# New distribution of the left-over patch-embedding steps over the attention cycles, with reordered transposes, evacuations and loads on four engines

A Trainium2 kernel in raw Bass, reviewed for correctness before it was run.

## The reference

~~~python
import numpy as np
import jax
import jax.numpy as jnp
def _softmax(x, axis=-1):
    return jax.nn.softmax(x, axis=axis)
def _gelu(x):
    return jax.nn.gelu(x, approximate=True)
def _silu(x):
    return jax.nn.silu(x)
def _sigmoid(x):
    return jax.nn.sigmoid(x)
def _layernorm(x, axis=-1, eps=1e-05):
    m = jnp.mean(x, axis=axis, keepdims=True)
    v = jnp.var(x, axis=axis, keepdims=True)
    return (x - m) / jnp.sqrt(v + eps)
def _scatter_add(tgt, idx, src, axis=0):
    return tgt.at[idx].add(src)
def _segment_sum(src, seg, n):
    return jax.ops.segment_sum(src, seg, n)
kernel_name = 'mk_audio_tower_d1_tok_audfeat512_r4_428c8b'
def setup_inputs(seed: int=0):
    np.random.seed(seed)
    _w = jnp.asarray
    def _rec_inputs():
        import jax
        import jax.numpy as jnp
        _rk = jax.random.key(seed)
        x = 7.22013e-05 + 1.00017 * jax.random.normal(jax.random.fold_in(_rk, 1), (16, 512, 128), jnp.float32)
        return x
    x = _rec_inputs()
    def _L0_tok_setup():
        import jax, jax.numpy as jnp
        import numpy as np
        PATCH_SIZES = [8, 16, 32]
        STRIDE_RATIO = 0.5
        CTX = 512
        NUM_FEATURES = 128
        D_MODEL = 128
        BATCH = 32
        def _n_patches(p):
            s = max(1, int(p * STRIDE_RATIO))
            return (CTX - p) // s + 1
        def _extract_patches(x, patch_size, stride):
            n = (x.shape[1] - patch_size) // stride + 1
            idx = jnp.arange(n)[:, None] * stride + jnp.arange(patch_size)[None, :]
            w = x[:, idx, :]
            return w.reshape(x.shape[0], n, patch_size * x.shape[2])
        def _forward(x, W0, b0, pos0, W1, b1, pos1, W2, b2, pos2, scale_emb):
            params = [(W0, b0, pos0), (W1, b1, pos1), (W2, b2, pos2)]
            outs = []
            for i, (p, (W, b, pos)) in enumerate(zip(PATCH_SIZES, params)):
                s = max(1, int(p * STRIDE_RATIO))
                pt = _extract_patches(x, p, s)
                y = jnp.einsum('bnk,dk->bnd', pt, W) + b
                n = pt.shape[1]
                y = y + pos[:, :n, :] + scale_emb[i]
                outs.append(y)
            return jnp.concatenate(outs, axis=1)
        key = jax.random.key(seed)
        ks = jax.random.split(key, 12)
        inp = {'x': jax.random.normal(ks[0], (BATCH, CTX, NUM_FEATURES), dtype=jnp.float32)}
        for i, p in enumerate(PATCH_SIZES):
            k_in = p * NUM_FEATURES
            n = _n_patches(p)
            inp[f'W{i}'] = jax.random.normal(ks[1 + 3 * i], (D_MODEL, k_in), dtype=jnp.float32) / np.sqrt(k_in)
            inp[f'b{i}'] = jax.random.normal(ks[2 + 3 * i], (D_MODEL,), dtype=jnp.float32) / np.sqrt(k_in)
            inp[f'pos{i}'] = 0.02 * jax.random.normal(ks[3 + 3 * i], (1, n, D_MODEL), dtype=jnp.float32)
        inp['scale_emb'] = jax.random.normal(ks[10], (len(PATCH_SIZES), D_MODEL), dtype=jnp.float32)
        return inp
    _L0_tok_all = _L0_tok_setup()
    _L0_tok_in = {k: v for k, v in _L0_tok_all.items() if k in ('W0', 'b0', 'pos0', 'W1', 'b1', 'pos1', 'W2', 'b2', 'pos2', 'scale_emb')}
    del _L0_tok_all
    def _L0_attn_setup():
        import jax, jax.numpy as jnp
        import numpy as np
        from math import sqrt
        key = jax.random.key(seed)
        k1, k2, k3, k4 = jax.random.split(key, 4)
        bs, N, D, H = (2, 1024, 128, 8)
        z = jax.random.normal(k1, (bs, N, D), dtype=jnp.float32)
        w_qkv = jax.random.normal(k2, (3 * D, D), dtype=jnp.float32) * (1.0 / sqrt(D))
        w_agg = jax.random.normal(k3, (D, D), dtype=jnp.float32) * (1.0 / sqrt(D))
        b_agg = jax.random.normal(k4, (D,), dtype=jnp.float32) * 0.01
        return {'z': z, 'w_qkv': w_qkv, 'w_agg': w_agg, 'b_agg': b_agg}
    _L0_attn_all = _L0_attn_setup()
    _L0_attn_in = {k: v for k, v in _L0_attn_all.items() if k in ('w_qkv', 'w_agg', 'b_agg')}
    del _L0_attn_all
    def _L0_ffn_setup():
        import jax, jax.numpy as jnp
        import numpy as np
        NUM_EXPERTS = 8
        TOP_K = 2
        key = jax.random.key(seed)
        k0, k1, k2, k3, k4 = jax.random.split(key, 5)
        sl, bs, hs, ffn = (512, 2, 128, 512)
        T = sl * bs
        x = jax.random.normal(k0, (sl, bs, hs), jnp.float32)
        expert_weights = jax.random.uniform(k1, (T, TOP_K), jnp.float32)
        expert_indices = jax.random.randint(k2, (T, TOP_K), 0, NUM_EXPERTS)
        w1 = jax.random.normal(k3, (NUM_EXPERTS, hs, ffn), jnp.float32) * hs ** (-0.5)
        w2 = jax.random.normal(k4, (NUM_EXPERTS, ffn, hs), jnp.float32) * ffn ** (-0.5)
        return dict(x=x, expert_weights=expert_weights, expert_indices=expert_indices, w1=w1, w2=w2)
    _L0_ffn_all = _L0_ffn_setup()
    _L0_ffn_in = {k: v for k, v in _L0_ffn_all.items() if k in ('expert_weights', 'expert_indices', 'w1', 'w2')}
    del _L0_ffn_all
    return {'x': x, 'L0_tok_W0': _L0_tok_in['W0'], 'L0_tok_b0': _L0_tok_in['b0'], 'L0_tok_pos0': _L0_tok_in['pos0'], 'L0_tok_W1': _L0_tok_in['W1'], 'L0_tok_b1': _L0_tok_in['b1'], 'L0_tok_pos1': _L0_tok_in['pos1'], 'L0_tok_W2': _L0_tok_in['W2'], 'L0_tok_b2': _L0_tok_in['b2'], 'L0_tok_pos2': _L0_tok_in['pos2'], 'L0_tok_scale_emb': _L0_tok_in['scale_emb'], 'L0_attn_w_qkv': _L0_attn_in['w_qkv'], 'L0_attn_w_agg': _L0_attn_in['w_agg'], 'L0_attn_b_agg': _L0_attn_in['b_agg'], 'L0_ffn_expert_weights': _L0_ffn_in['expert_weights'], 'L0_ffn_expert_indices': _L0_ffn_in['expert_indices'], 'L0_ffn_w1': _L0_ffn_in['w1'], 'L0_ffn_w2': _L0_ffn_in['w2']}
def reference(x, L0_tok_W0, L0_tok_b0, L0_tok_pos0, L0_tok_W1, L0_tok_b1, L0_tok_pos1, L0_tok_W2, L0_tok_b2, L0_tok_pos2, L0_tok_scale_emb, L0_attn_w_qkv, L0_attn_w_agg, L0_attn_b_agg, L0_ffn_expert_weights, L0_ffn_expert_indices, L0_ffn_w1, L0_ffn_w2):
    import jax
    import jax.numpy as jnp
    def _L0_tok_ref(x, W0, b0, pos0, W1, b1, pos1, W2, b2, pos2, scale_emb):
        import jax, jax.numpy as jnp
        import numpy as np
        PATCH_SIZES = [8, 16, 32]
        STRIDE_RATIO = 0.5
        CTX = 512
        NUM_FEATURES = 128
        D_MODEL = 128
        BATCH = 32
        def _n_patches(p):
            s = max(1, int(p * STRIDE_RATIO))
            return (CTX - p) // s + 1
        def _extract_patches(x, patch_size, stride):
            n = (x.shape[1] - patch_size) // stride + 1
            idx = jnp.arange(n)[:, None] * stride + jnp.arange(patch_size)[None, :]
            w = x[:, idx, :]
            return w.reshape(x.shape[0], n, patch_size * x.shape[2])
        def _forward(x, W0, b0, pos0, W1, b1, pos1, W2, b2, pos2, scale_emb):
            params = [(W0, b0, pos0), (W1, b1, pos1), (W2, b2, pos2)]
            outs = []
            for i, (p, (W, b, pos)) in enumerate(zip(PATCH_SIZES, params)):
                s = max(1, int(p * STRIDE_RATIO))
                pt = _extract_patches(x, p, s)
                y = jnp.einsum('bnk,dk->bnd', pt, W) + b
                n = pt.shape[1]
                y = y + pos[:, :n, :] + scale_emb[i]
                outs.append(y)
            return jnp.concatenate(outs, axis=1)
        return _forward(x, W0, b0, pos0, W1, b1, pos1, W2, b2, pos2, scale_emb)
    def _L0_attn_ref(z, w_qkv, w_agg, b_agg):
        import jax, jax.numpy as jnp
        import numpy as np
        from math import sqrt
        bs, N, D = z.shape
        H = 8
        Dh = D // H
        qkv = jnp.einsum('bnd,ed->bne', z, w_qkv).reshape(bs, N, 3, H, Dh)
        q, k, v = jnp.moveaxis(qkv, 2, 0)
        q = q.transpose(0, 2, 1, 3)
        k = k.transpose(0, 2, 1, 3)
        v = v.transpose(0, 2, 1, 3)
        scores = jnp.einsum('bhnd,bhmd->bhnm', q, k) / sqrt(Dh)
        attn = jax.nn.softmax(scores, axis=-1)
        sa = jnp.einsum('bhnm,bhmd->bhnd', attn, v)
        sa = sa.transpose(0, 2, 1, 3).reshape(bs, N, H * Dh)
        out = jnp.einsum('bnd,ed->bne', sa, w_agg) + b_agg
        return out
    def _L0_ffn_ref(x, expert_weights, expert_indices, w1, w2):
        import jax, jax.numpy as jnp
        import numpy as np
        NUM_EXPERTS = 8
        TOP_K = 2
        in_shape = x.shape
        hs = in_shape[-1]
        x_flat = x.reshape(-1, hs)
        T = x_flat.shape[0]
        flat_ids = expert_indices.reshape(-1)
        order = jnp.argsort(flat_ids)
        bin_ids = flat_ids[order]
        token_ids = order // TOP_K
        xg = x_flat[token_ids]
        y = jnp.zeros_like(xg)
        for e in range(NUM_EXPERTS):
            h = jax.nn.gelu(xg @ w1[e], approximate=False)
            y = jnp.where((bin_ids == e)[:, None], h @ w2[e], y)
        w = expert_weights.reshape(-1)[order][:, None]
        out = jnp.zeros((T, hs), x.dtype).at[token_ids].add(w * y)
        return out.reshape(in_shape)
    h = _L0_tok_ref(x, L0_tok_W0, L0_tok_b0, L0_tok_pos0, L0_tok_W1, L0_tok_b1, L0_tok_pos1, L0_tok_W2, L0_tok_b2, L0_tok_pos2, L0_tok_scale_emb)
    h = h + _L0_attn_ref(_layernorm(h, axis=-1), L0_attn_w_qkv, L0_attn_w_agg, L0_attn_b_agg)
    h = h + _L0_ffn_ref(_layernorm(h, axis=-1), L0_ffn_expert_weights, L0_ffn_expert_indices, L0_ffn_w1, L0_ffn_w2)
    return h
_drawn_inputs = setup_inputs
def setup_inputs(seed=0):
    import zlib
    import numpy as np
    out = dict(_drawn_inputs(seed))
    spreads = {}
    factors = {'L0_tok_b0': 3.687,
     'L0_tok_pos0': 6.07,
     'L0_tok_b1': 5.791,
     'L0_tok_pos1': 8.0,
     'L0_tok_b2': 8.0,
     'L0_tok_pos2': 8.0,
     'L0_attn_b_agg': 8.0}
    for name, (base, spread) in spreads.items():
        noise = np.random.default_rng([zlib.crc32(name.encode()), seed]).standard_normal(out[name].shape)
        drawn = base * np.exp(spread * noise) if base else spread * noise
        out[name] = jnp.asarray(drawn.astype(out[name].dtype))
    for name, factor in factors.items():
        out[name] = (out[name] * factor).astype(out[name].dtype)
    return out
~~~

## The kernel before

This version passed the check below.

Parts that the change does not touch are left out, as marked.

~~~python
from contextlib import ExitStack
import concourse.bass as bass
from concourse import mybir
F32 = mybir.dt.float32
F32R = mybir.dt.float32r
I32 = mybir.dt.int32
U32 = mybir.dt.uint32
ALU = mybir.AluOpType
ACT = mybir.ActivationFunctionType
AX_X = mybir.AxisListType.X
P = 128
BATCH, CTX = 16, 512
PATCHES = (8, 16, 32)
N_SCALE = tuple((CTX - p) // (p // 2) + 1 for p in PATCHES)
N_AT = (0, N_SCALE[0], N_SCALE[0] + N_SCALE[1])
N = sum(N_SCALE)
N0 = 104
N1 = N - N0
TILE_N = (N0, N1)
NE = N + 1
NB = -(-N // 32)
TAPS = sum(PATCHES)
TAP_AT = (0, PATCHES[0], PATCHES[0] + PATCHES[1])
GROUP = 8
GROUPS = BATCH // GROUP
HEADS, DH = 8, 16
HALF = HEADS // 2
EPS = 1e-5
PHASES = 4
T_FFN, TOP_K, EXPERTS, FFN = 1024, 2, 8, 512
FC = FFN // P
N_TILES = T_FFN * TOP_K // P + EXPERTS - 1
FFN_B = -(-T_FFN // N)
FJ = 2 * FFN_B
COLS = FJ * TOP_K
def ffn_rows(b, t):
    return max(0, min(TILE_N[t], T_FFN - N * b - N0 * t))
FFN_TILES = [(b, t) for b in range(FFN_B) for t in range(2) if ffn_rows(b, t)]
def table(b, t):
    return FFN_B * t + b
ROW = 132
ID, WEIGHT = P, P + 1
NO_TOKEN = 4096.0
E0 = 7
ROUND_TILES = (3, 3, 3, 3, 3, 3, 3, 2)
ROUNDS = len(ROUND_TILES)
ROUND = max(ROUND_TILES)
TILES_BEFORE = [sum(ROUND_TILES[:n]) for n in range(ROUNDS + 1)]
assert TILES_BEFORE[-1] == N_TILES
WT_PARTS = ((0, 4), (4, 8), (8, 16), (16, 24), (24, 32), (32, 40), (40, 48), (48, 56))
X_SUBS = (2, 2)
X_PARTS = (tuple((0, 0, ph, ph + 1) for ph in range(PHASES))
           + tuple((g, sub, ph, ph + 2) for g, sub in ((0, 1), (1, 0), (1, 1)) for ph in (0, 2)))
def unit(scale, g, b0, nb):
    return scale, g, ((0, N_SCALE[scale], b0, nb),)
UNITS = (unit(0, 0, 0, 4), unit(1, 0, 0, 4), unit(2, 0, 0, 8), unit(0, 0, 4, 4), unit(1, 0, 4, 4),
         unit(0, 1, 0, 4), unit(1, 1, 0, 8), unit(2, 1, 0, 8), unit(0, 1, 4, 4))
FIRST = 3
UNIT_AT = {0: 0, 1: 127, 2: 190}
PLAN = {-2: (3, 11, 0, 0, 0), -1: (4, 6, 0, 16, 20), 0: (4, 8, 0, 6, 10), 1: (2, 6, 2, 5, 6), 2: (3, 7, 2, 4, 6),
        3: (4, 9, 4, 8, 8), 4: (4, 10, 4, 8, 14), 5: (4, 8, 4, 8, 12), 6: (2, 5, 2, 5, 10)}
PLACES = 6
MAX_ROW = (1, 3)
FIRST_ZEROS = 13
LAST_ZEROS = (3, 3)
FIRSTS = (0, 2, 1, 0)
SECOND = (2, 1, 0, 1)
C_IDENT, C_TRI, C_ONES, C_IOTA = 0, P, 2 * P, 3 * P
C_THR = C_IOTA + COLS * EXPERTS
C_LT = C_THR + P
C_TILE = C_LT + 64
C_IDS = C_TILE + N_TILES * EXPERTS
C_SEL = C_IDS + COLS
C_FREE = C_SEL + 2 * P
C_END = C_FREE + 1
def piece_cols(piece):
    return piece[1] * piece[3]
FIRST_TAPS = (0, 1, 4, 5, 2, 3, 6, 7)
def steps_of(u):
    scale, g, pieces = UNITS[u]
    if u == 0:
        return [(u, k, i, c) for k in range(3) for c in FIRST_TAPS for i in range(len(pieces))]
    ks = (0, 1, 2) if u < FIRST else (0, 2, 1)
    return [(u, k, i, c) for i in range(len(pieces)) for k in ks for c in range(PATCHES[scale])]
LEFT = [s for u in range(FIRST, len(UNITS)) for s in steps_of(u)]
def unit_ends():
    ends, at = {}, 0
    for c in sorted(PLAN):
        for half in range(2):
            much = sum(PLAN[c][2:] if half else PLAN[c][:2])
            for s in LEFT[at:at + much]:
                if s == steps_of(s[0])[-1]:
                    assert s is LEFT[at + much - 1], (c, half, s)
                    ends[(c, half)] = s[0]
            at += much
    assert at == len(LEFT), (at, len(LEFT))
    return ends
UNIT_ENDS = unit_ends()
def units_for(b):
    return 1 + max(u for u, (scale, g, pieces) in enumerate(UNITS)
                   if any(GROUP * g + p[2] <= b < GROUP * g + p[2] + p[3] for p in pieces))
def x_parts_for(g, piece, taps):
    first, n, b0, nb = piece
    size = GROUP // X_SUBS[g]
    subs = range(b0 // size, (b0 + nb - 1) // size + 1)
    phases = {c % PHASES for c in taps}
    return 1 + max(m for m, (gg, sub, p0, p1) in enumerate(X_PARTS)
                   if gg == g and sub in subs and phases & set(range(p0, p1)))
def build(nc, x0, x1, wt, pos, bias, wqkv, wagg, bagg, consts, ew, ei, w1, w2, z0, out):
    with ExitStack() as ctx:
        def sb(name, shape, dt=F32):
            return ctx.enter_context(nc.sbuf_tensor(name, shape, dt))
        def sem(name):
            return ctx.enter_context(nc.semaphore(name))
        x_of = (x0, x1)
        bias_sb = sb("bias_sb", [P, 6])
        comb = sb("comb", [P, N])
        wqkv_sb = sb("wqkv_sb", [P, 3, P])
        wagg_sb = sb("wagg_sb", [P, P])
        bagg_sb = sb("bagg_sb", [P, P])
        c_sb = sb("c_sb", [P, C_END])
        ident_r = sb("ident_r", [P, P], F32R)
        hT = sb("hT", [P, GROUPS, GROUP, N])
        h_sb = sb("h_sb", [P, 2, P])
# ... lines 125 to 171 left out
        with nc.sbuf_tensor("counts", [P, 2, COLS, EXPERTS], F32) as counts, \
                nc.sbuf_tensor("onehot", [P, COLS, EXPERTS], F32) as onehot, \
                nc.sbuf_tensor("ahead0", [P, 16 + COLS, EXPERTS], F32) as ahead0, \
                nc.sbuf_tensor("ahead1", [P, 16 + COLS, EXPERTS], F32) as ahead1, \
                nc.sbuf_tensor("rank", [P, COLS, EXPERTS], F32) as rank, \
                nc.sbuf_tensor("cmp_t", [P, EXPERTS, 16], F32) as cmp_t, \
                nc.sbuf_tensor("te_t", [P, N_TILES, EXPERTS], F32) as te_t:
            pass
        ahead = (ahead0, ahead1)
        h1k = sb("h1k", [P, FFN_B, 2, P])
        h1 = sb("h1", [P, 2, 2, P])
        def x_shape(g):
            return [P, X_SUBS[g], PHASES, CTX // PHASES, GROUP // X_SUBS[g]]
        with nc.sbuf_tensor("x_raw0", x_shape(0), F32) as x_raw0, \
                nc.sbuf_tensor("x_hi0", x_shape(0), F32R) as x_hi0, \
                nc.sbuf_tensor("x_raw1", x_shape(1), F32) as x_raw1, \
                nc.sbuf_tensor("x_hi1", x_shape(1), F32R) as x_hi1, \
                nc.sbuf_tensor("w_raw", [P, TAPS, P], F32) as w_raw, \
                nc.sbuf_tensor("w_hi", [P, TAPS, P], F32R) as w_hi:
            pass
        with nc.sbuf_tensor("x_lo0", x_shape(0), F32R) as x_lo0, \
                nc.sbuf_tensor("x_gap0", x_shape(0), F32), \
                nc.sbuf_tensor("x_lo1", x_shape(1), F32R) as x_lo1, \
                nc.sbuf_tensor("x_gap1", x_shape(1), F32), \
                nc.sbuf_tensor("w_lo", [P, TAPS, P], F32R) as w_lo:
# ... lines 197 to 207 left out
        s_ps = ctx.enter_context(nc.psum_tensor("s_ps", [P, 4, 512], F32))
        m_ps = ctx.enter_context(nc.psum_tensor("m_ps", [P, 3, 512], F32))
        e_ps = ctx.enter_context(nc.psum_tensor("e_ps", [P, 512], F32))
# ... lines 211 to 222 left out
        def agg_bank(b):
            return e_ps[:, 2 * P:4 * P] if b == BATCH - 2 else m_ps[:, 0, 2 * P:4 * P]
        def pair_of(banks):
            return m_ps[:, 1:3] if banks == 2 else s_ps[:, 2 * banks:2 * banks + 2]
        z_dram = nc.dram_tensor("z_slots", (N_TILES * P, ROW), F32, kind="Internal").ap()
        rows = out.rearrange("b n d -> (b n) d")
# ... lines 229 to 272 left out
        def _(sp):
# ... lines 274 to 276 left out
            def load_x(m):
                g, sub, p0, p1 = X_PARTS[m]
                sp.dma_start(x_raw[g][:, sub, p0:p1], x_of[g][:, sub, p0:p1]).then_inc(x_in[m], 16)
            load_x(0)
            load_x(1)
# ... lines 282 to 308 left out
            def place(b, pair, odd, u, parts):
                half = HALF * DH
                to, of = pair[odd:P:2, b % 2, u], qk[half * u:half * (u + 1), parts]
                sp.dma_start(to.bitcast(F32), of.bitcast(F32)).then_inc(qk_placed[b % 2], 16)
            def place_qk(b):
                sp.wait_ge(qk_hi_ready, b + 1)
                if b < 2:
                    sp.wait_ge(units_set, 2)
                else:
                    sp.wait_ge(s2_done, 2 * b - 2)
                for u in range(2):
                    place(b, pair_a, 0, u, slice(0, 2))
                sp.wait_ge(qk_lo_ready, b + 1)
                for u in range(2):
                    place(b, pair_a, 1, u, slice(0, 4, 3))
                for u in range(2):
                    place(b, pair_b, 0, u, slice(1, 3))
            def store_h1k(b):
                sp.wait_ge(h1_ready, b + 1)
                sp.dma_start(out[b][0:N0, :], h1k[0:N0, b, 0, :]).then_inc(first_stored, 16)
                sp.dma_start(out[b][N0:N, :], h1k[0:N1, b, 1, :]).then_inc(first_stored, 16)
            def store_h1(b):
                sp.wait_ge(h1_ready, b + 1)
                if b == BATCH - 1:
                    for i in range(2):
                        sp.wait_ge(y_out[i], 16 * sum(ROUND_TILES[i::2]))
                sp.dma_start(out[b][0:N0, :], h1[0:N0, b % 2, 0, :]).then_inc(stored[b % 2], 16)
                if b == BATCH - 1:
                    return
                sp.dma_start(out[b][N0:N, :], h1[0:N1, b % 2, 1, :]).then_inc(stored[b % 2], 16)
            def load_zs(n):
                if n:
                    sp.wait_ge(zs_turned, n)
                    sp.wait_ge(idx_ready, n)
                    sp.wait_ge(slot_w_ready, n)
                sp.dma_start(zs[:, 0:ROUND_TILES[n], :],
                             z_dram[TILES_BEFORE[n] * P:TILES_BEFORE[n + 1] * P, :].rearrange("(i p) d -> p i d", p=P)
                             ).then_inc(zs_in, 16)
            for c in range(-1, BATCH + 1):
                n = c - E0
                if c + 1 < BATCH:
                    place_qk(c + 1)
                if 1 <= c <= EXPERTS // 2:
                    load_experts(2 * c - 2, 2 * c)
                if n == -1:
                    for i in range(2):
                        sp.wait_ge(scattered[i], 16 * TOP_K * len([b for b, t in FFN_TILES if b % 2 == i]))
                    load_zs(0)
                if n == 0:
                    load_zs(1)
                if 0 <= n < ROUNDS - 2:
                    load_zs(n + 2)
                if 0 < c <= FFN_B:
                    store_h1k(c - 1)
                if FFN_B < c < BATCH - 1:
                    store_h1(c - 1)
                elif c == BATCH:
                    store_h1(c - 2)
                    store_h1(c - 1)
            for i in range(2):
                sp.wait_ge(stored[i], 32 * len([b for b in range(FFN_B, BATCH) if b % 2 == i]))
        @block.gpsimd
        def _(pool):
            g = nc.gpsimd
            g.memset(zero[:], 0.0).then_inc(zero_set, 1)
            g.memset(eps_t[:], EPS)
            g.memset(mhalf_t[:], -0.5)
            g.memset(qk[:, :, N:NE].bitcast(F32), 0.0)
            g.memset(q_max[:, :, N:NE].bitcast(F32), 0.0)
            g.memset(pair_b[:].bitcast(F32), 0.0)
            g.memset(nmax[:].bitcast(F32), 0.0)
            g.memset(z2[:], 0.0)
            g.memset(o_raw[:], 1.0)
            g.memset(v_aug[:], 0.0).then_inc(pads_set, 1)
            pool.wait_ge(pads_set, 1)
            g.memset(v_aug[:, :, :, :, DH:DH + 1], 1.0).then_inc(pads_set, 1)
            def stage1(b):
                if b == 0:
                    pool.wait_ge(agg_in, 32)
                pool.wait_ge(mv_ready, b * 2 + 2)
                g.tensor_tensor(var_eps[:], mv[:, :, 1], eps_t[:], ALU.add).then_inc(eps_added, 1)
                pool.wait_ge(eps_added, b + 1)
                g.tensor_tensor(rstd[:], var_eps[:], mhalf_t[:], ALU.pow).then_inc(rstd_ready, 1)
            def keep_h(b):
# ... lines 393 to 424 left out
            def scatter_y(n, i):
                if not (0 <= n < ROUNDS and i < ROUND_TILES[n]):
                    return
                if n == ROUNDS - 1:
                    pool.wait_ge(y_last, i + 1)
                else:
                    pool.wait_ge(y_ready, TILES_BEFORE[n] + i + 1)
                if i == 0:
                    pool.wait_ge(idx_ready, n + 1)
                if i:
                    pool.wait_ge(y_out[n % 2], 16 * (sum(ROUND_TILES[n % 2:n:2]) + i))
                elif n:
                    pool.wait_ge(y_out[(n - 1) % 2], 16 * sum(ROUND_TILES[(n - 1) % 2:n:2]))
                else:
                    pool.wait_ge(first_stored, 32 * FFN_B)
                at = TILES_BEFORE[n] + i
# ... lines 441 to 462 left out
            for c in range(-2, BATCH):
# ... lines 464 to 475 left out
                if 0 <= b < FFN_B:
# ... lines 477 to 483 left out
                    if b == FFN_B - 1:
                        scatter(b, 1, 0)
                if 0 < n <= ROUNDS and paced:
                    first_scores(c, 1)
                scatter_y(n - 1, 0)
                if n >= 0:
                    fetch_w1(n + 1, 0, 2)
                if 0 < n <= ROUNDS and paced:
                    second_scores(c, 0)
                scatter_y(n - 1, 1)
# ... lines 494 to 500 left out
                if n >= 0:
                    fetch_w1(n + 1, 2, ROUND)
                if 0 < n <= ROUNDS and paced:
                    second_scores(c, 1)
                scatter_y(n - 1, 2)
                if n >= 0 and c + 2 < BATCH:
                    keep_h(c + 2)
                if 0 <= b < FFN_B - 1:
# ... lines 509 to 513 left out
        def _(act):
# ... lines 515 to 545 left out
            def weigh_y(n):
# ... lines 547 to 549 left out
                if n >= 2:
                    act.wait_ge(y_out[n % 2], 16 * sum(ROUND_TILES[n % 2:n:2]))
                act.wait_ge(slot_w_ready, n + 1)
                for i in range(ROUND_TILES[n]):
# ... lines 554 to 556 left out
            def last_y(i):
                n, at = ROUNDS - 1, TILES_BEFORE[ROUNDS - 1] + i
                act.wait_ge(y_last_done, i + 1)
                if i == 0:
                    act.wait_ge(y_out[n % 2], 16 * sum(ROUND_TILES[n % 2:n:2]))
                    act.wait_ge(slot_w_ready, n + 1)
                s.activation(y_sb[:, n % 2, i, :], e_ps[:, i * P:(i + 1) * P], ACT.Copy,
                             scale=slot_w[:, at:at + 1]).then_inc(y_last, 1)
            def last_exps(b):
                act.wait_ge(w1_ready, N_TILES)
                for i, (banks, f, blk) in enumerate(zip(SECOND, (0, 0, 1, 1), (0, 1, 0, 1))):
# ... lines 568 to 571 left out
                    s.activation(last_probs[0:n, blk, 2 * f:2 * f + 2].rearrange("p t u n -> p t (u n)"),
                                 pair_of(banks)[0:n, :, 0:2 * NE], ACT.Exp, scale=DH ** -0.5).then_inc(probs_ready, 1)
            def gelu(n, i):
                if not (0 <= n < ROUNDS and i < ROUND_TILES[n]):
                    return
                act.wait_ge(hid_done, TILES_BEFORE[n] + i + 1)
                s.activation(hidT[:, i].rearrange("p c s -> p (c s)"), e_ps[:] if i % 2 else m_ps[:, 1, :],
                             ACT.Gelu).then_inc(hidT_ready, 1)
            def load_table(func):
# ... lines 581 to 585 left out
            def hi_x(m):
                g, sub, p0, p1 = X_PARTS[m]
                act.wait_ge(x_in[m], 16)
                s.copy(x_hi[g][:, sub, p0:p1], x_raw[g][:, sub, p0:p1]).then_inc(x_hi_ready, 1)
            def counts_copy():
                act.wait_ge(counted, 2)
# ... lines 592 to 597 left out
            hi_x(0)
            hi_x(1)
            hi_w(1)
            hi_x(2)
            hi_x(3)
            hi_w(2)
            hi_w(3)
            hi_x(4)
            hi_x(5)
            hi_w(4)
            hi_w(5)
            hi_w(6)
            hi_w(7)
            counts_copy()
            act.wait_ge(consts_in, 16)
            load_table(ACT.Exp)
            act.wait_ge(pads_set, 1)
            for c in range(-2, BATCH):
                n = c - E0
                experts = 0 <= n < ROUNDS
                if c == BATCH - 1:
                    half_nmaxT_copy(c)
                    last_exps(c)
                    continue
                weigh_y(n - 1)
                if 0 <= c + 1 < BATCH:
                    zT_copy(c + 1)
                if experts:
                    load_table(ACT.Gelu)
                if c - 1 >= 0:
                    o_raw_copy(c - 1)
                if n == 0:
                    qk_high(c + 1)
                gelu(n, 0)
                gelu(n, 1)
                if n > 0:
                    qk_high(c + 1)
                gelu(n, 2)
                if experts:
                    load_table(ACT.Exp)
                elif 0 <= c + 1 < BATCH:
                    qk_high(c + 1)
                if not experts and c + 2 < BATCH:
                    h_copy(c + 2)
                if c == -2:
                    hi_x(6)
                    hi_x(7)
                if c == 0:
                    hi_x(8)
                    hi_x(9)
                if 0 <= c < BATCH:
                    exps(c, 0)
                if n == ROUNDS - 1:
                    last_y(0)
                if 0 <= c < BATCH:
                    exps(c, 1)
                if n == ROUNDS - 1:
                    last_y(1)
            act.wait_ge(h1_ready, BATCH + 1)
            for i in range(2):
                act.wait_ge(y_out[i], 16 * sum(ROUND_TILES[i::2]))
            s.dma_start(out[BATCH - 1][N0:N, :], h1[0:N1, (BATCH - 1) % 2, 1, :]).then_inc(stored[(BATCH - 1) % 2], 16)
        @block.vector
        def _(dve):
            v = nc.vector
            v.memset(m_ps[:], 0.0).then_inc(psum_set, 1)
            def hT_evac(u):
                scale, g, pieces = UNITS[u]
                bank = s_ps[:, u] if u < FIRST else e_ps
                dve.wait_ge(tok_done, u + 1)
                at = 0
                for i, (first, n, b0, nb) in enumerate(pieces):
# ... lines 670 to 684 left out
            def lo_x(m):
                g, sub, p0, p1 = X_PARTS[m]
                dve.wait_ge(x_hi_ready, m + 1)
                v.tensor_tensor(x_lo[g][:, sub, p0:p1], x_raw[g][:, sub, p0:p1],
                                x_hi[g][:, sub, p0:p1].bitcast(F32), ALU.subtract).then_inc(x_lo_ready, 1)
            steps = [0]
            def link(ins):
# ... lines 692 to 823 left out
            def residual(b):
                dve.wait_ge(agg_done, b + 1)
                dve.wait_ge(hb_ready, b + 1)
                if b < FFN_B:
                    dst = h1k[:, b]
                else:
                    dst = h1[:, b % 2]
                    if b - 2 >= FFN_B:
# ... lines 832 to 865 left out
            def ffn_z(b):
# ... lines 867 to 869 left out
                for t in range(2):
                    v.tensor_scalar(z2[:, b % 2, t, 0, 0:P], h1k[:, b, t, :], mv2[:, t, 0:1], rstd2[:, t:t + 1],
                                    ALU.subtract, ALU.mult).then_inc(z2_ready, 1)
            def zsT_evac(n):
                if not 0 <= n < ROUNDS:
                    return
# ... lines 876 to 895 left out
            prepare_comb()
            hT_evac(0)
            prepare_consts()
            set_units()
            route_onehot()
            hT_evac(1)
            route_ahead()
            route_tiles()
            hT_evac(2)
            for c in range(-2, BATCH + 1):
                n = c - E0
                if (c - 1, 1) in UNIT_ENDS:
                    hT_evac(UNIT_ENDS[(c - 1, 1)])
                if c == BATCH - 1:
                    last_maxima(c)
                elif 0 <= c < BATCH:
                    maxima(c, 0)
                if c == 0:
                    v_copy(0)
                    lo_x(7)
                if 0 <= c - 2 < FFN_B:
                    ffn_z(c - 2)
                if n == 0:
                    zsT_evac(0)
                if 0 <= c < BATCH - 1:
                    maxima(c, 1)
                if c == BATCH:
                    last_norm(c - 1)
                    residual(c - 2)
                    last_residual(c - 1)
                    continue
                if c == BATCH - 1:
                    nmaxT_copy(c)
                elif c >= -1:
                    qk_low(c + 1)
                    if c >= 0:
                        take_max(c)
                if n >= 0:
                    if c + 2 < BATCH:
                        late_h_copy(c + 2)
                    zsT_evac(n + 1)
                    if c + 2 < BATCH:
                        ln_stats(c + 2)
                if c - 1 >= 0:
                    turn(c - 1)
                if c == BATCH - 1:
                    last_pads(c)
                if (c, 0) in UNIT_ENDS:
                    hT_evac(UNIT_ENDS[(c, 0)])
                if c - 1 >= 0:
                    norm(c - 1)
                if n < 0:
                    ln_stats(c + 2)
                if c == -2:
                    route_pairs()
                if c == 0:
                    route_slots()
                if c + 2 < BATCH:
                    ln_z(c + 2)
                if c == -2:
                    route_ends()
                    lo_x(6)
                if n == 2:
                    v.tensor_copy(sel_r[:].rearrange("p u n -> p (u n)"), c_sb[:, C_SEL:C_FREE]).then_inc(consts_r, 1)
                if 0 < c + 1 < BATCH:
                    v_copy(c + 1)
                if c == 1:
                    lo_x(8)
                if c == 2:
                    lo_x(9)
                if 0 <= c - 1 < BATCH - 2:
                    residual(c - 1)
                if 0 <= c - 1 < FFN_B:
                    ffn_stats(c - 1)
        @block.tensor
        def _(pe):
            def tok(u, k, i, c):
                scale, g, pieces = UNITS[u]
                part = [n for n, (lo, hi) in enumerate(WT_PARTS) if lo == TAP_AT[scale] + c]
                if part and k == 0:
                    pe.wait_ge(w_hi_ready, part[0] + 1)
                if part and k == 2:
                    pe.wait_ge(w_lo_ready, part[0] + 1)
                first, n, b0, nb = pieces[i]
                st, t = PATCHES[scale] // 2, TAP_AT[scale] + c
                size = GROUP // X_SUBS[g]
                s0, subs = b0 // size, max(1, nb // size)
                w_part = w_lo if k == 2 else w_hi
                x_part = x_lo[g] if k == 1 else x_hi[g]
                m0, step = (first * st + c) // PHASES, st // PHASES
                at = sum(piece_cols(p) for p in pieces[:i])
                bank = s_ps[:, u] if u < FIRST else e_ps
                ms = slice(m0, m0 + (n - 1) * step + 1, step)
                if subs == 1:
                    dst = bank[:, at:at + n * nb].rearrange("p (n b) -> p n b", n=n)
                    src = x_part[:, s0, c % PHASES, ms, :]
                else:
                    dst = bank[:, at:at + n * nb].rearrange("p (s n b) -> p s n b", s=subs, n=n)
                    src = x_part[:, s0:s0 + subs, c % PHASES, ms, :]
# ... lines 995 to 999 left out
            def tok_waits(u, k, i, c):
                scale, g, pieces = UNITS[u]
                taps = (c,) if u == 0 else range(PATCHES[scale])
                if k == 0:
                    if i == 0 and u > FIRST:
                        pe.wait_ge(hT_ready, u)
                    pe.wait_ge(x_hi_ready, x_parts_for(g, pieces[i], taps))
                elif k == 1:
                    pe.wait_ge(x_lo_ready, x_parts_for(g, pieces[i], taps))
            def keep(much, done, count):
                if much:
                    pe.wait_ge(done, count)
                for _ in range(much):
                    pe.matmul(m_ps[:, 2, 0:P], zero[:], zero[:], start=True, stop=True)
            left = list(LEFT)
            def tok_some(much):
                for _ in range(much):
                    u, k, i, c = left.pop(0)
                    if c == 0:
                        tok_waits(u, k, i, c)
                    tok(u, k, i, c)
            def h_turn(b):
                pe.wait_ge(hT_ready, units_for(b))
                if b:
# ... lines 1024 to 1029 left out
                pe.transpose(m_ps[0:N1, 1, P:2 * P], h[:, N0:N], ident).then_inc(h_turned, 1)
            def z_turn(b):
                pe.wait_ge(z_ready, b * 2 + 2)
                pe.transpose(m_ps[:, 2, 0:N0], z_sb[0:N0, 0, :], ident[0:N0, 0:N0])
# ... lines 1034 to 1055 left out
            def s1(b, blk):
                if blk == 0:
                    pe.wait_ge(qk_placed[b % 2], 16 * PLACES * (b // 2 + 1))
                    if b:
                        pe.wait_ge(probs_ready, 4 * b)
                    else:
                        pe.wait_ge(hT_ready, FIRST)
                        pe.wait_ge(counts_ready, 1)
                else:
                    pe.wait_ge(max_ready, 4 * b + 2)
                for u in range(2):
# ... lines 1067 to 1069 left out
            def s1_pair(b, i):
# ... lines 1071 to 1077 left out
                elif i == 2:
                    pe.wait_ge(probs_ready, 4 * b)
                else:
                    pe.wait_ge(max_ready, 4 * b + 1)
                heads, dst = range(2 * f, 2 * f + 2), pair_of(FIRSTS[i])
# ... lines 1083 to 1086 left out
            def place_pair(b, f):
# ... lines 1088 to 1090 left out
                for blk in range(2):
                    n = TILE_N[blk]
                    w = N0 if blk == 0 else NE - N0
                    mm = pe.matmul(e_ps[64 * f:64 * f + 64, N0 * blk:N0 * blk + w],
                                   nmax[0:n, blk, 2 * f:2 * f + 2].rearrange("p t r -> p (t r)").bitcast(F32),
                                   ident[0:n, 0:w], start=True, stop=True)
                mm.then_inc(max_placed, 1)
            def s2_pair_products(b, i):
                f, blk = divmod(i, 2)
                if i < 3:
                    pe.wait_ge(max_ready, 4 * b + 2 + i)
                else:
                    pe.wait_ge(probs_ready, 4 * b + 2)
                heads, dst = range(2 * f, 2 * f + 2), pair_of(SECOND[i])
# ... lines 1105 to 1107 left out
            def s2_pair_maxima(b, i):
                f, blk = divmod(i, 2)
                n, dst = TILE_N[blk], pair_of(SECOND[i])
                if f:
                    pe.wait_ge(nmaxT_ready, 1)
                else:
                    pe.wait_ge(max_half, 1)
                pe.wait_ge(consts_r, 2)
# ... lines 1116 to 1121 left out
            def place_max(b):
                pe.wait_ge(max_ready, b * 4 + 4)
                pe.wait_ge(zT_ready, b + 2)
                for blk in range(2):
                    n = TILE_N[blk]
                    w = N0 if blk == 0 else NE - N0
                    mm = pe.matmul(m_ps[:, 2, N0 * blk:N0 * blk + w], nmax[0:n, blk].rearrange("p t r -> p (t r)"),
                                   ident_r[0:n, 0:w], start=True, stop=True)
                mm.then_inc(max_placed, 1)
            def s2(b, blk):
                if blk == 0:
                    pe.wait_ge(max_ready, 4 * b + 4)
                else:
                    pe.wait_ge(probs_ready, 4 * b + 2)
                for u in range(2):
# ... lines 1137 to 1167 left out
            def aggregate(b):
                pe.wait_ge(oT_ready, b + 1)
                bank = agg_bank(b)
                if b + 1 < BATCH - 1:
                    pe.wait_ge(qk_lo_ready, b + 3)
                else:
                    pe.wait_ge(max_half, 1)
                    pe.wait_ge(nmaxT_ready, 1)
# ... lines 1176 to 1182 left out
            def zs_turn(n):
# ... lines 1184 to 1186 left out
                if n:
                    pe.wait_ge(hidT_ready, TILES_BEFORE[n - 1] + 2)
                else:
                    pe.wait_ge(hT_ready, len(UNITS))
                    pe.wait_ge(w2_in, 16 * EXPERTS // 2)
                for i in range(ROUND_TILES[n]):
                    mm = pe.transpose(e_ps[:, i * P:(i + 1) * P], zs[:, i, 0:P], ident)
                mm.then_inc(zs_turned, 1)
            def hidden(n, i):
                if not (0 <= n < ROUNDS and i < ROUND_TILES[n]):
                    return
                pe.wait_ge(zsT_ready, n + 1)
# ... lines 1199 to 1201 left out
                elif i == 1:
                    if n:
                        pe.wait_ge(y_ready, TILES_BEFORE[n])
                else:
                    pe.wait_ge(hidT_ready, TILES_BEFORE[n] + i - 1)
                for c in range(FC):
                    mm = pe.matmul((e_ps if i % 2 else m_ps[:, 1])[:, c * P:(c + 1) * P],
                                   w1_now[:, i, c * P:(c + 1) * P], zsT[:, i, :], start=True, stop=True)
                mm.then_inc(hid_done, 1)
# ... lines 1211 to 1231 left out
            for u in range(FIRST):
                for s in steps_of(u):
                    if s[3] == 0 or u == 0:
                        tok_waits(*s)
                        if u == 2 and s[1:3] == (2, 0):
                            pe.wait_ge(consts_in, 16)
                            pe.wait_ge(onehot_ready, 1)
# ... lines 1239 to 1243 left out
            pe.wait_ge(consts_r, 1)
            pe.wait_ge(psum_set, 1)
            pe.wait_ge(wqkv_in, 16)
            pe.wait_ge(agg_in, 32)
            def last_cycle(b):
                s1_pair(b, 0)
                s1_pair(b, 1)
                down(ROUNDS - 1, 1, ROUND)
                s1_pair(b, 2)
                pv(b - 1, range(0, 1))
                s1_pair(b, 3)
                place_pair(b, 0)
                s2_pair_products(b, 0)
                s2_pair_maxima(b, 0)
                pv(b - 1, range(1, 2))
                s2_pair_products(b, 1)
                s2_pair_maxima(b, 1)
                place_pair(b, 1)
                s2_pair_products(b, 2)
                s2_pair_maxima(b, 2)
                s2_pair_products(b, 3)
                s2_pair_maxima(b, 3)
                keep(LAST_ZEROS[0], probs_ready, 4 * b + 1)
                last_pv(b, 0)
                last_pv(b, 1)
                aggregate(b - 1)
                keep(LAST_ZEROS[1], probs_ready, 4 * b + 4)
                last_aggregate(b)
            for c in range(-2, BATCH):
                if c == BATCH - 1:
                    last_cycle(c)
                    continue
                n = c - E0
                here, ahead1, ahead2, behind = 0 <= c < BATCH, 0 <= c + 1 < BATCH, c + 2 < BATCH, c - 1 >= 0
                p1, p2, pm, p3, p4 = PLAN.get(c, (0, 0, 0, 0, 0))
                if here:
                    s1(c, 0)
                if behind:
                    pv(c - 1)
                if here:
                    s1(c, 1)
                tok_some(p1)
                if n == 0:
                    zs_turn(0)
                else:
                    hidden(n, 1)
                if ahead1:
                    project_qk(c + 1)
                if n == 0:
                    hidden(n, 0)
                    hidden(n, 1)
                hidden(n, 2)
                if ahead2 and n < 0:
                    h_turn(c + 2)
                tok_some(p2)
                if here:
                    place_max(c)
                if n >= 0:
                    zs_turn(n + 1)
                if ahead2 and n >= 0:
                    h_turn(c + 2)
                tok_some(pm)
                if here:
                    s2(c, 0)
                tok_some(p3)
                down(n, 0, 1 if n == ROUNDS - 1 else 2)
                if here:
                    s2(c, 1)
                if behind:
                    aggregate(c - 1)
                if ahead1:
                    project_v(c + 1)
                if n < ROUNDS - 1:
                    down(n, 2, ROUND)
                tok_some(p4)
                if n >= 0:
                    hidden(n + 1, 0)
                if ahead2:
                    z_turn(c + 2)
def constants(np):
    c = np.zeros((P, C_END), np.float32)
    c[:, C_IDENT:C_IDENT + P] = np.eye(P)
    c[:, C_TRI:C_TRI + P] = np.triu(np.ones((P, P)), 1)
    c[:, C_ONES:C_ONES + P] = 1.0
    c[:, C_IOTA:C_IOTA + COLS * EXPERTS] = np.tile(np.arange(EXPERTS), COLS)
    c[:, C_THR:C_THR + P] = np.tile(np.arange(16) * P, EXPERTS)
    c[:, C_LT:C_LT + 64] = np.tril(np.ones((EXPERTS, EXPERTS)), -1).reshape(-1)
    c[:, C_TILE:C_TILE + N_TILES * EXPERTS] = np.repeat(np.arange(N_TILES), EXPERTS)
    for b, t in FFN_TILES:
        token = N * b + N0 * t + np.arange(P)
        for k in range(TOP_K):
            c[:, C_IDS + table(b, t) * TOP_K + k] = token
    c[:, C_FREE] = (BATCH - 1) * N + np.arange(P)
    for t in range(HALF):
        for u in range(2):
            c[32 * t + MAX_ROW[u], C_SEL + P * u:C_SEL + P * (u + 1)] = 1.0
    return c
def by_table(np, a, rest):
    out = np.full((P, FJ, TOP_K), rest, a.dtype)
    for b, t in FFN_TILES:
        n, at = ffn_rows(b, t), N * b + N0 * t
        out[0:n, table(b, t)] = a[at:at + n]
    return out
def free_slots(np):
    rows = np.zeros((N_TILES * P, ROW), np.float32)
    rows[:, ID] = NO_TOKEN
    return rows
def kernel(**inputs):
    import numpy as np
    import concourse.bacc as bacc
    from concourse.bass_utils import run_bass_kernel_spmd
    a = {k: np.asarray(v) for k, v in inputs.items()}
    xt = a["x"].transpose(2, 0, 1).reshape(P, GROUPS, GROUP, CTX)
# ... lines 1357 to 1376 left out
    aps = [nc.dram_tensor(k, v.shape, mybir.dt.from_np(v.dtype), kind="ExternalInput").ap() for k, v in arrays.items()]
    out = nc.dram_tensor("out", (BATCH, N, P), F32, kind="ExternalOutput").ap()
# ... lines 1379 to 1382 left out
~~~

## The change

The change gives TensorE better filler work inside each attention cycle. `PLAN` gains a sixth slot `p0` between the two score blocks, and part of the first-half work moves behind `place_max`. `z_turn` moves from the end of one cycle into the next, behind `s1(c, 0)`. The second hidden tile comes after `project_qk`, unit evacuations and `zsT_evac` run earlier on VectorE, and `load_zs(1)` is issued sooner, so that engines wait less on each other.

~~~diff
--- before.py
+++ after.py
@@ -56,10 +56,10 @@
 UNITS = (unit(0, 0, 0, 4), unit(1, 0, 0, 4), unit(2, 0, 0, 8), unit(0, 0, 4, 4), unit(1, 0, 4, 4),
          unit(0, 1, 0, 4), unit(1, 1, 0, 8), unit(2, 1, 0, 8), unit(0, 1, 4, 4))
 FIRST = 3
 UNIT_AT = {0: 0, 1: 127, 2: 190}
-PLAN = {-2: (3, 11, 0, 0, 0), -1: (4, 6, 0, 16, 20), 0: (4, 8, 0, 6, 10), 1: (2, 6, 2, 5, 6), 2: (3, 7, 2, 4, 6),
-        3: (4, 9, 4, 8, 8), 4: (4, 10, 4, 8, 14), 5: (4, 8, 4, 8, 12), 6: (2, 5, 2, 5, 10)}
+PLAN = {-2: (0, 3, 11, 0, 0, 0), -1: (0, 4, 6, 0, 12, 12), 0: (16, 8, 0, 0, 7, 8), 1: (0, 5, 4, 0, 9, 6), 2: (0, 5, 5, 0, 9, 5),
+        3: (0, 4, 5, 0, 16, 10), 4: (0, 8, 8, 0, 14, 6), 5: (0, 8, 8, 0, 12, 6), 6: (0, 5, 4, 0, 9, 6)}
 PLACES = 6
 MAX_ROW = (1, 3)
 FIRST_ZEROS = 13
 LAST_ZEROS = (3, 3)
@@ -86,9 +86,9 @@
 def unit_ends():
     ends, at = {}, 0
     for c in sorted(PLAN):
         for half in range(2):
-            much = sum(PLAN[c][2:] if half else PLAN[c][:2])
+            much = sum(PLAN[c][3:] if half else PLAN[c][:3])
             for s in LEFT[at:at + much]:
                 if s == steps_of(s[0])[-1]:
                     assert s is LEFT[at + much - 1], (c, half, s)
                     ends[(c, half)] = s[0]
@@ -345,18 +345,18 @@
                              z_dram[TILES_BEFORE[n] * P:TILES_BEFORE[n + 1] * P, :].rearrange("(i p) d -> p i d", p=P)
                              ).then_inc(zs_in, 16)
             for c in range(-1, BATCH + 1):
                 n = c - E0
+                if n == 0:
+                    load_zs(1)
                 if c + 1 < BATCH:
                     place_qk(c + 1)
                 if 1 <= c <= EXPERTS // 2:
                     load_experts(2 * c - 2, 2 * c)
                 if n == -1:
                     for i in range(2):
                         sp.wait_ge(scattered[i], 16 * TOP_K * len([b for b, t in FFN_TILES if b % 2 == i]))
                     load_zs(0)
-                if n == 0:
-                    load_zs(1)
                 if 0 <= n < ROUNDS - 2:
                     load_zs(n + 2)
                 if 0 < c <= FFN_B:
                     store_h1k(c - 1)
@@ -628,11 +628,11 @@
                     o_raw_copy(c - 1)
                 if n == 0:
                     qk_high(c + 1)
                 gelu(n, 0)
-                gelu(n, 1)
                 if n > 0:
                     qk_high(c + 1)
+                gelu(n, 1)
                 gelu(n, 2)
                 if experts:
                     load_table(ACT.Exp)
                 elif 0 <= c + 1 < BATCH:
@@ -929,20 +929,19 @@
                 elif c >= -1:
                     qk_low(c + 1)
                     if c >= 0:
                         take_max(c)
+                if (c, 0) in UNIT_ENDS:
+                    hT_evac(UNIT_ENDS[(c, 0)])
                 if n >= 0:
+                    zsT_evac(n + 1)
                     if c + 2 < BATCH:
                         late_h_copy(c + 2)
-                    zsT_evac(n + 1)
-                    if c + 2 < BATCH:
                         ln_stats(c + 2)
                 if c - 1 >= 0:
                     turn(c - 1)
                 if c == BATCH - 1:
                     last_pads(c)
-                if (c, 0) in UNIT_ENDS:
-                    hT_evac(UNIT_ENDS[(c, 0)])
                 if c - 1 >= 0:
                     norm(c - 1)
                 if n < 0:
                     ln_stats(c + 2)
@@ -1274,38 +1273,39 @@
                     last_cycle(c)
                     continue
                 n = c - E0
                 here, ahead1, ahead2, behind = 0 <= c < BATCH, 0 <= c + 1 < BATCH, c + 2 < BATCH, c - 1 >= 0
-                p1, p2, pm, p3, p4 = PLAN.get(c, (0, 0, 0, 0, 0))
+                p0, p1, p2, pm, p3, p4 = PLAN.get(c, (0, 0, 0, 0, 0, 0))
                 if here:
                     s1(c, 0)
+                if ahead1:
+                    z_turn(c + 1)
                 if behind:
                     pv(c - 1)
+                tok_some(p0)
                 if here:
                     s1(c, 1)
-                tok_some(p1)
                 if n == 0:
                     zs_turn(0)
-                else:
-                    hidden(n, 1)
                 if ahead1:
                     project_qk(c + 1)
                 if n == 0:
                     hidden(n, 0)
-                    hidden(n, 1)
+                hidden(n, 1)
                 hidden(n, 2)
                 if ahead2 and n < 0:
                     h_turn(c + 2)
-                tok_some(p2)
+                tok_some(p1)
                 if here:
                     place_max(c)
+                tok_some(p2)
                 if n >= 0:
                     zs_turn(n + 1)
-                if ahead2 and n >= 0:
-                    h_turn(c + 2)
                 tok_some(pm)
                 if here:
                     s2(c, 0)
+                if ahead2 and n >= 0:
+                    h_turn(c + 2)
                 tok_some(p3)
                 down(n, 0, 1 if n == ROUNDS - 1 else 2)
                 if here:
                     s2(c, 1)
@@ -1317,10 +1317,8 @@
                     down(n, 2, ROUND)
                 tok_some(p4)
                 if n >= 0:
                     hidden(n + 1, 0)
-                if ahead2:
-                    z_turn(c + 2)
 def constants(np):
     c = np.zeros((P, C_END), np.float32)
     c[:, C_IDENT:C_IDENT + P] = np.eye(P)
     c[:, C_TRI:C_TRI + P] = np.triu(np.ones((P, P)), 1)
~~~

## The check

The check is the build for the chip, then a run in the instruction-level simulator with its race detector on. The run must end, and the outputs must be finite and agree with the reference within bounds. The ways it can end:

A. it passes
B. a data race: two accesses to the same memory (SBUF, PSUM or DRAM) that nothing orders, a PSUM bank conflict among them
C. a semaphore race: a wait that different increments can meet, or an increment or clear that is not ordered with a wait and can change what the wait sees
D. deadlock or hang: instructions wait on each other for ever, whether the build finds the cycle, the simulator stops, or the run times out
E. NaN or inf turns up in an output or on the way
F. wrong values: finite, but they differ from the reference by more than the check allows
G. a read of memory that was never written or still holds another tile's data, or an access out of bounds
H. the build refuses the kernel: no space, an operand or instruction that the hardware rules do not allow, or a check of the builder such as low-precision accumulation
I. the chip stops the program with an error

## The review, before the run

**Plan totals.** The units in `LEFT` take 24, 48, 24, 48, 96 and 24 steps, so units 3 to 8 end at 24, 72, 96, 144, 240 and 264. The new plan's running totals after each half cycle are:
- c=-2: 14, 14
- c=-1: 24, 48
- c=0: 72, 87
- c=1: 96, 111
- c=2: 121, 135
- c=3: 144, 170
- c=4: 186, 206
- c=5: 222, 240
- c=6: 249, 264

Every unit ends on a half boundary and the total is 264, so both asserts in `unit_ends` hold. The ends are the same as before: (-1,0), (0,0), (1,0), (3,0), (5,1), (6,1).

**Evacuation against the next unit (`e_ps`).** Unit u starts behind `pe.wait_ge(hT_ready, u)`. Unit 4 starts in p3 of c=-1, after `hT_evac(3)`. Unit 5 starts in p3 of c=0. `hT_evac(4)` follows `take_max(0)`, whose `place_max(0)` TensorE has already issued. Unit 6 starts the same way at c=1. These are safe.

**`z_turn` (`m_ps` bank 2).** It covers batches 0 to 15, as before. Its `z_ready` comes from `ln_z(c + 1)` in VectorE's cycle c-1, after `take_max(c - 1)`. The next writer, `place_max(c)`, waits `zT_ready, b + 2`. Safe.

**`load_zs(1)` ahead of `place_qk(8)`.** It needs `zs_turned` 1, which TensorE gives at c=7 after `s1(7, 1)`. That depends on `place_qk(7)` but not on `place_qk(8)`, so there is no cycle.

**`gelu(n, 1)` behind `qk_high`.** TensorE moved `hidden(n, 1)` behind `project_qk` as well, so both orders agree.

**`h_turn`.** For n<0, `units_for(4)` is 5 at c=2 and `units_for(8)` is 8 at c=6. Both units were evacuated earlier. For n>=0 it now follows `s2(c, 0)`, and `late_h_copy` follows `zsT_evac` to match.

**Input parts against the steps.** This place deserves the least trust, because no assert covers it. `tok_waits` with k == 1 runs `pe.wait_ge(x_lo_ready, x_parts_for(...))`.
- Unit 5 needs 8. Its k=1 block starts at step 88, in c=1, and `lo_x(7)` ran in VectorE's c=0. Safe.
- Unit 6 is `unit(1, 1, 0, 8)`. It spans both subs of group 1, so `x_parts_for` gives 10 and `lo_x(9)` must be complete.

Unit 6 occupies steps 96 to 143 with ks = (0, 2, 1). Its k=0 steps are 96–111, k=2 are 112–127, and k=1 starts at step 128.

In the old plan, c=2 began at 109. Its pm took 119–120, p3 took 121–124 and p4 took 125–130. Step 128 was therefore in p4, after `project_v(c + 1)`.

In the new plan, c=2 is `(0, 5, 5, 0, 9, 5)` and begins at 111. Its p1 takes 111–115, p2 takes 116–120 and p3 takes 121–129. Step 128 is now in p3, which TensorE issues before `s2(c, 1)`, `aggregate(c - 1)` and `project_v(c + 1)`.

VectorE's c=2 ends with `if 0 < c + 1 < BATCH: v_copy(c + 1)` and only later `if c == 2: lo_x(9)`. `v_copy(3)` must wait for `project_v(3)`. Its body is left out, but the loop positions fix the pairing: `project_v(c + 1)` in TensorE's cycle c feeds it.

So with `x_lo_ready` at 9:
- TensorE stops at step 128 waiting for 10.
- VectorE stops in `v_copy(3)` waiting for `project_v(3)`.
- `project_v(3)` sits behind step 128 in TensorE's stream.

As the overview page of the Trainium skill says, each engine runs its own instruction stream and they synchronise only through semaphores. Nothing else can raise `x_lo_ready`: ten parts exist, and the tenth is `lo_x(9)`. The two engines wait on each other, and the others stall behind them.

No race, uninitialised read or illegal operand turns up before c=2. Dtypes, shapes and numerics are unchanged, because only the order moves.

A 3%, B 2%, C 1%, D 92%, E 0%, F 1%, G 0%, H 1%, I 0%.

Forecast: D

## The result

The version deadlocked.

~~~text
DeadlockException: Deadlock detected!
simulate(): machine quiescent with 45 timeline(s) still parked — deadlock:
  core 0 I-123: parked on SemWait { wait: SyncWait { sync_type: semaphore, id: 171, ant_name: Some("h1_ready"), wait_mode: sem_ge_imm, wait_value: Some(2), wait_reg: None }, receive_overhead_ns: 0 }
  core 0 I-1591: parked on SemWait { wait: SyncWait { sync_type: semaphore, id: 162, ant_name: Some("s2_done"), wait_mode: sem_ge_imm, wait_value: Some(6), wait_reg: None }, receive_overhead_ns: 8 }
  core 0 I-1592: parked on DeviceAcquire { device: Engine { engine: Activation, component: WAIT_STAGE }, role: OTHER, parts: DeviceParts { mask: 65535, mode: 0 } }
  core 0 I-1594: parked on DeviceAcquire { device: Engine { engine: Activation, component: WAIT_STAGE }, role: OTHER, parts: DeviceParts { mask: 65535, mode: 0 } }
  core 0 I-1596: parked on DeviceAcquire { device: Engine { engine: Activation, component: WAIT_STAGE }, role: OTHER, parts: DeviceParts { mask: 65535, mode: 0 } }
  core 0 I-2138: parked on SemWait { wait: SyncWait { sync_type: semaphore, id: 149, ant_name: Some("v_done"), wait_mode: sem_ge_imm, wait_value: Some(4), wait_reg: None }, receive_overhead_ns: 7 }
  core 0 I-2140: parked on DeviceAcquire { device: Engine { engine: DVE, component: WAIT_STAGE }, role: OTHER, parts: DeviceParts { mask: 65535, mode: 0 } }
  core 0 I-2143: parked on DeviceAcquire { device: Engine { engine: DVE, component: WAIT_STAGE }, role: OTHER, parts: DeviceParts { mask: 65535, mode: 0 } }
  core 0 I-3407: parked on DeviceAcquire { device: Engine { engine: PE, component: WAIT_STAGE }, role: OTHER, parts: DeviceParts { mask: 65535, mode: 0 } }
  core 0 I-3407: parked on SemWait { wait: SyncWait { sync_type: semaphore, id: 135, ant_name: Some("x_lo_ready"), wait_mode: sem_ge_imm, wait_value: Some(10), wait_reg: None }, receive_overhead_ns: 29 }
  core 0 I-3408: parked on DeviceAcquire { device: Engine { engine: PE, component: WAIT_STAGE }, role: OTHER, parts: DeviceParts { mask: 65535, mode: 0 } }
  core 0 I-3410: parked on DeviceAcquire { device: Engine { engine: PE, component: WAIT_STAGE }, role: OTHER, parts: DeviceParts { mask: 65535, mode: 0 } }
  core 0 I-3411: parked on DeviceAcquire { device: Engine { engine: PE, component: WAIT_STAGE }, role: OTHER, parts: DeviceParts { mask: 65535, mode: 0 } }
  core 0 I-3412: parked on DeviceAcquire { device: Engine { engine: PE, component: WAIT_STAGE }, role: OTHER, parts: DeviceParts { mask: 65535, mode: 0 } }
[cut]
~~~

## The repair

A later version passed the same check. Against the failing version:

~~~diff
--- before.py
+++ after.py
@@ -952,21 +952,21 @@
                 if c + 2 < BATCH:
                     ln_z(c + 2)
                 if c == -2:
                     route_ends()
                     lo_x(6)
                 if n == 2:
                     v.tensor_copy(sel_r[:].rearrange("p u n -> p (u n)"), c_sb[:, C_SEL:C_FREE]).then_inc(consts_r, 1)
                 if 0 < c + 1 < BATCH:
                     v_copy(c + 1)
+                if c == 0:
+                    lo_x(8)
                 if c == 1:
-                    lo_x(8)
-                if c == 2:
                     lo_x(9)
                 if 0 <= c - 1 < BATCH - 2:
                     residual(c - 1)
                 if 0 <= c - 1 < FFN_B:
                     ffn_stats(c - 1)
         @block.tensor
         def _(pe):
             def tok(u, k, i, c):
                 scale, g, pieces = UNITS[u]
~~~

## Why

**The cycle has two engines and two semaphores.** The log gives both ends. TensorE (PE) is parked with `x_lo_ready` and `wait_value: Some(10)`. VectorE (DVE) is parked with `v_done` and `wait_value: Some(4)`.

**TensorE's position.** A wait for 10 comes from `pe.wait_ge(x_lo_ready, x_parts_for(g, pieces[i], taps))`. Unit 5 covers only sub 0 of group 1 and asks for 8. Unit 6, `unit(1, 1, 0, 8)`, covers both subs and asks for 10.

Unit 6 holds steps 96–143 in the order k = 0, 2, 1 with 16 taps each, so its k=1 block starts at step 128. That is the first wait for `x_lo_ready` at 10 in the stream.

The new `PLAN` has handed out 111 steps when c=2 begins. With `2: (0, 5, 5, 0, 9, 5)`, p1 takes 111–115, p2 takes 116–120, and p3 takes 121–129. TensorE therefore stops inside `tok_some(p3)` of c=2. Behind it in code order stand `s2(c, 1)`, `aggregate(c - 1)` and `project_v(c + 1)`, which is `project_v(3)`.

**VectorE's position.** In its c=2, `v_copy(c + 1)`, that is `v_copy(3)`, comes first. `if c == 2:` with `lo_x(9)` comes after it. There are ten parts in `X_PARTS`, so only `lo_x(9)` can bring `x_lo_ready` from 9 to 10.

`v_copy(3)` waits for `project_v(3)`, which is behind TensorE's wait. The bodies of `v_copy` and `project_v` are left out, but `v_done` at 4 fits batch 3 with one increment per batch.

**The other parked engines agree.**
- ScalarE waits for `s2_done` 6. `place_qk` counts two per batch, so the sixth increment is `s2(2, 1)`, also behind p3.
- A wait for `h1_ready` 2 fits `store_h1k(1)` on the sync engine. It needs `residual(1)`, which is behind VectorE's `v_copy(3)`.

**Why the old plan ran.** It had handed out 109 steps at the start of c=2. Its pm took 119–120, p3 took 121–124 and p4 took 125–130. Step 128 lay in p4, which follows `project_v(c + 1)`, so VectorE could pass `v_copy(3)` and reach `lo_x(9)`. No line stated that dependence. The `lo_x` calls stayed where they were while step 128 moved ahead.

**The repair.** `lo_x(9)` moves to VectorE's c=1 and `lo_x(8)` to its c=0. The tenth increment then stands behind `v_copy(2)`, which needs `project_v(2)`. TensorE issues that in c=1, before any step of c=2.

The moved calls add no new cycle that the shown lines reveal. `lo_x(9)` needs `hi_x(9)`, which ScalarE issues in its c=0 before `exps(c, 0)`. The increments still come in the order 8, 9, so the count keeps its meaning.

This cures the fault: the wait for 10 stays, and its producer no longer depends on the waiter. Moving `lo_x(9)` is what breaks the cycle. With `lo_x(8)` left in c=1 and `lo_x(9)` put after it, the count would also reach 10 in c=1 (not run). Changing c=2's last two plan entries from 9, 5 to 7, 7 would put step 128 back in p4 (not run).

The repair leaves the moves of `load_zs(1)`, `z_turn`, `gelu(n, 1)`, `zsT_evac` and `h_turn` as they were, and the repaired version passed. They are not the cause. The cut part of the list is not shown.

## On a chip

Yes, the kernel would hang: the cycle lies in the program's own semaphore waits, and the Trainium skill's "Debugging Trainium Hangs" page names an unsatisfiable set of waits as a cause of kernel hangs. The skill's TensorE page says matmuls stay in program order, so `project_v(3)` could not overtake the stopped step. No chip run is shown.

## The review in hindsight

The review was right in letter and cause. The deciding step was to number the steps of unit 6 and find where its k=1 block falls under each plan: "Step 128 was therefore in p4, after `project_v(c + 1)`" against "Step 128 is now in p3". It then placed `lo_x(9)` behind `v_copy(3)` in VectorE's c=2, which closed the cycle.

Both predicted waits appear in the log: `x_lo_ready` at 10, and `v_done` at 4 for the pairing of `v_copy(3)` with `project_v(3)`. The review inferred that pairing from loop positions because the bodies were left out, and said so.

It also said that no assert covers the input parts: the asserts in `unit_ends` check the total and the unit ends, so a plan can satisfy both and still put a step ahead of its input. No real flaw shows in the result.

## What to carry to other kernels

When filler work is redistributed over a software pipeline, list every wait inside that work. For each one, find the producer's position in the other engine's stream, and check that nothing in front of the producer needs something issued behind the wait. Matching totals and unit ends do not show this, because a step can cross one producer call without changing any count. Here, moving step 128 from behind `project_v(3)` to in front of it was enough to stop the whole kernel.
